# A change to a kernel

A Trainium2 kernel in Tile. Each change is traced through the code before it is run; then its result is given, and at the end why.

## The inputs

The reference program's inputs, by name, type and shape:

~~~text
x: float32 [8, 100, 512]
ctx_1024: float32 [8, 722, 512]
L0_attn_Wi: float32 [512, 512]
L0_attn_bi: float32 [512]
L0_attn_Wg: float32 [512, 512]
L0_attn_bg: float32 [512]
L0_attn_Wo: float32 [512, 512]
L0_attn_bo: float32 [512]
L0_xattn_gamma_media: float32 [512]
L0_xattn_beta_media: float32 [512]
L0_xattn_gamma_lat: float32 [512]
L0_xattn_beta_lat: float32 [512]
L0_xattn_Wq: float32 [512, 1024]
L0_xattn_bq: float32 [1024]
L0_xattn_Wkv: float32 [512, 2048]
L0_xattn_bkv: float32 [2048]
L0_xattn_Wo: float32 [1024, 512]
L0_xattn_bo: float32 [512]
L0_ffn_Wr: float32 [512, 8]
L0_ffn_br: float32 [8]
L0_ffn_W1: float32 [8, 512, 2048]
L0_ffn_W2: float32 [8, 2048, 512]
~~~

## The kernel

This version passes the check below.

~~~python
from contextlib import ExitStack
import concourse.bass as bass
import concourse.tile as tile
from concourse import mybir
from concourse.masks import make_identity
from concourse._compat import with_exitstack
F32 = mybir.dt.float32
FR = mybir.dt.float32r
F16 = mybir.dt.float16
I32 = mybir.dt.int32
U32 = mybir.dt.uint32
AF = mybir.ActivationFunctionType
ALU = mybir.AluOpType
AX = mybir.AxisListType
PSUM = bass.MemoryType.PSUM
DRAM = bass.MemoryType.DRAM
P = 128
B, TQ, D = 8, 100, 512
NT = B * TQ
KD = D // P
M = 722
S = M + TQ
NKT = 7
H, DH = 8, 128
INNER = H * DH
NE, FF = 8, 2048
EPS = 1e-5
SCALE = DH ** -0.5
ROWS = H * TQ
MANUAL = {mybir.EngineType.PE, mybir.EngineType.DVE, mybir.EngineType.Activation}
class Kern:
    def __init__(self, ctx, tc, io):
        self.tc, self.nc, self.io = tc, tc.nc, io
        nc = tc.nc
        self.const = ctx.enter_context(tc.tile_pool(name="const", bufs=1))
        self.dram = ctx.enter_context(tc.tile_pool(name="scratch", bufs=1, space=DRAM))
        self.ps = ctx.enter_context(tc.tile_pool(name="ps", bufs=2, space=PSUM))
        self.small = ctx.enter_context(tc.tile_pool(name="small", bufs=4))
        self.ident = self.const.tile([P, P], F32, name="ident")
        make_identity(nc, self.ident)
        self.nw = 0
        self.mhalf = self.const.tile([P, 8], F32, name="mhalf")
        nc.gpsimd.memset(self.mhalf, -0.5)
    def pools(self, st):
        return lambda n, bufs, side="left": st.enter_context(
            self.tc.tile_pool(name=n, bufs=bufs, side=side, reuse_waits="tile"))
    def big(self, name):
        return self.ps.tile([P, 2, 512], F32, tag="big", name=name)
    def acc(self, name):
        return self.ps.tile([P, 512], F32, tag="acc", name=name)
    def tr(self, name):
        return self.ps.tile([P, 4, P], F32, tag="tr", name=name)
    def split(self, hi, lo, src):
        self.nc.scalar.copy(hi, src)
        self.nc.vector.tensor_tensor(lo, src, hi.bitcast(F32), ALU.subtract)
    def mm3(self, out, pairs):
        n = len(pairs)
        for i, ((ah, al), (bh, bl)) in enumerate(pairs):
            self.nc.tensor.matmul(out, al, bh, start=(i == 0), stop=False)
            self.nc.tensor.matmul(out, ah, bl, start=False, stop=False)
            self.nc.tensor.matmul(out, ah, bh, start=False, stop=(i == n - 1))
    def rows_bcast(self, pool, src, n, parts, name):
        t = pool.tile([parts, n], F32, name=name)
        self.nc.sync.dma_start(t, src.rearrange("(o n) -> o n", o=1).to_broadcast([parts, n]))
        return t
    def rstd(self, out, var, n, parts):
        self.nc.vector.tensor_scalar(out, var, EPS, None, ALU.add)
        self.nc.gpsimd.tensor_tensor(out, out, self.mhalf[:parts, :n], ALU.pow)
    def stats(self, mv, src, parts):
        st = self.small.tile([P, 6], F32, tag="st", name="st")
        self.nc.vector.bn_stats(st[:parts], src)
        self.nc.vector.bn_aggr(mv, st[:parts])
    def norm(self, out, src, parts, act=False):
        mv = self.small.tile([P, 2], F32, tag="mv", name="mv")[:parts]
        r = self.small.tile([P, 1], F32, tag="r", name="r")[:parts]
        self.stats(mv, src, parts)
        self.rstd(r, mv[:, 1:2], 1, parts)
        if act:
            self.nc.vector.scalar_tensor_tensor(mv[:, 0:1], mv[:, 0:1], -1.0, r, ALU.mult, ALU.mult)
            self.nc.scalar.activation(out, src, AF.Identity, bias=mv[:, 0:1], scale=r)
        else:
            self.nc.vector.tensor_scalar(out, src, mv[:, 0:1], r, ALU.subtract, ALU.mult)
    def norm_affine(self, out, src, g, b, parts):
        mv = self.small.tile([P, 2], F32, tag="mv", name="mv")[:parts]
        r = self.small.tile([P, 1], F32, tag="r", name="r")[:parts]
        self.stats(mv, src, parts)
        self.rstd(r, mv[:, 1:2], 1, parts)
        self.nc.vector.scalar_tensor_tensor(out, src, mv[:, 0:1], g, ALU.subtract, ALU.mult)
        self.nc.vector.scalar_tensor_tensor(out, out, r, b, ALU.mult, ALU.add)
    def transpose_split(self, hi, lo, src, parts, name):
        t = self.tr(name)
        for k in range(KD):
            self.nc.tensor.transpose(t[:, k, :parts], src[:, k * P:(k + 1) * P], self.ident[:parts, :parts])
        self.split(hi, lo, t[:, :, :parts])
    def weight(self, raws, splits, src, name):
        i = self.nw
        self.nw += 1
        raw = raws[i % len(raws)].tile([P, 4, 512], F32, tag="wraw", name=name + "_raw")
        self.nc.sync.dma_start(raw, src)
        sp = splits[i % len(splits)]
        hi = sp.tile([P, 4, 512], FR, tag="whi", name=name + "_hi")
        lo = sp.tile([P, 4, 512], FR, tag="wlo", name=name + "_lo")
        self.split(hi, lo, raw)
        return hi, lo
    def phase_ab(self, cst):
        nc, tc, io = self.nc, self.tc, self.io
        self.x1d = self.dram.tile([B, TQ, D], F32, name="x1d")
        self.lnd = self.dram.tile([2, B, TQ, D], F32, name="lnd")
        self.lntd = self.dram.tile([2, B, P, KD, TQ], F32, name="lntd")
        self.qpd = [self.dram.tile([P, KD, 4, ROWS], F32, name=f"qpd{i}") for i in range(2)]
        with ExitStack() as st:
            pool = self.pools(st)
            one, t2, wp = pool("ab1", 1), pool("abt", 3), pool("abw", 3)
            a2s, ast = st.enter_context(ExitStack()), st.enter_context(ExitStack())
            a2 = self.pools(a2s)("a2", 2, "right")
            wa = self.pools(ast)("wa", 1, "right")
            def col(src, n, name):
                t = one.tile([P, n], F32, name=name)
                nc.scalar.dma_start(t, src.rearrange("(t p) -> p t", p=P), allow_slow_non_contiguous=True)
                return t
            def piece(w, et, name):
                raw = wp.tile([P, KD, 256], F32, tag="wraw", name=name + "_raw")
                nc.sync.dma_start(raw, io[w][:, et * 256:(et + 1) * 256].rearrange("(k p) e -> p k e", p=P))
                t = [wa.tile([P, KD, 256], FR, name=f"{name}_{i}") for i in range(2)]
                nc.scalar.copy(t[0], raw)
                (nc.gpsimd if name == "wg0" else nc.vector).tensor_tensor(t[1], raw, t[0].bitcast(F32), ALU.subtract)
                return t
            def weight(src, name):
                hi = wp.tile([P, 4, 512], FR, tag="whi", name=name + "_hi")
                lo = wp.tile([P, 4, 512], FR, tag="wlo", name=name + "_lo")
                for i in range(2):
                    raw = wp.tile([P, 2, 512], F32, tag="wraw", name=f"{name}_raw{i}")
                    k = slice(2 * i, 2 * i + 2)
                    nc.sync.dma_start(raw, src[:, k, :])
                    self.split(hi[:, k, :], lo[:, k, :], raw)
                return hi, lo
            xnT = [one.tile([P, KD, NT], FR, tag=f"T{i}", name=f"xnT{i}") for i in range(2)]
            def load_x(p):
                x = a2.tile([TQ, 2, D], F32, tag="x", name=f"x{p}")
                nc.sync.dma_start(x, io["x"][2 * p:2 * p + 2].rearrange("b t d -> t b d"))
                return x
            def norm_x(p, x):
                for j in range(2):
                    b = 2 * p + j
                    xn = a2.tile([TQ, D], F32, tag="xn", name=f"xn{b}")
                    self.norm(xn, x[:, j, :], TQ, act=p > 1)
                    c = slice(b * TQ, (b + 1) * TQ)
                    self.transpose_split(xnT[0][:, :, c], xnT[1][:, :, c], xn, TQ, f"xnp{b}")
            xs = [load_x(0), load_x(1)]
            bg, bi = col(io["bg"], 4, "bg"), col(io["bi"], 4, "bi")
            norm_x(0, xs[0])
            wg = [piece("WgT", 0, "wg0")]
            wi = [piece("WiT", 0, "wi0")]
            norm_x(1, xs[1])
            wg.append(piece("WgT", 1, "wg1"))
            wi.append(piece("WiT", 1, "wi1"))
            xs = [load_x(2), load_x(3)]
            wo = weight(io["WoT"].rearrange("(k p) e -> p k e", p=P), "wo")
            bq = col(io["bq"], H, "bq")
            bo = self.rows_bcast(one, io["bo"], D, TQ, "bo")
            gl = self.rows_bcast(one, io["gl"], D, TQ, "gl")
            bl = self.rows_bcast(one, io["bl"], D, TQ, "bl")
            self.gm = self.rows_bcast(self.const, io["gm"], D, P, "gm")
            self.bm = self.rows_bcast(self.const, io["bm"], D, P, "bm")
            hT = [[t2.tile([P, 2, NT], FR, tag=f"h{i}", name=f"hT{i}_{p}") for i in range(2)] for p in range(2)]
            def gates(hf, et):
                c = slice(hf * 400, hf * 400 + 400)
                e = slice(et % 2 * P, (et % 2 + 1) * P)
                pt = self.big(f"ug{hf}{et}")
                for i, w in ((1, wg[et // 2]), (0, wi[et // 2])):
                    self.mm3(pt[:, i, :400], [((w[0][:, k, e], w[1][:, k, e]), (xnT[0][:, k, c], xnT[1][:, k, c])) for k in range(KD)])
                g = a2.tile([P, 2, 400], F32, tag="g", name=f"g{hf}{et}")
                g, u = g[:, 0, :], g[:, 1, :]
                nc.scalar.activation(g, pt[:, 1, :400], AF.Sigmoid, bias=bg[:, et:et + 1])
                nc.vector.tensor_scalar(u, g, -1.0, 1.0, ALU.mult, ALU.add)
                nc.vector.scalar_tensor_tensor(u, pt[:, 0, :400], bi[:, et:et + 1], u, ALU.add, ALU.mult)
                nc.vector.memset(g.rearrange("p (b t) -> p b t", t=TQ)[:, :, 0:1], 0.0)
                h = a2.tile([P, 400], F32, tag="h", name=f"h{hf}{et}")
                nc.vector.tensor_tensor_scan(h, g, u, 0.0, ALU.mult, ALU.add)
                t = hT[et // 2]
                self.split(t[0][:, et % 2, c], t[1][:, et % 2, c], h)
            lnT = []
            def latents(b):
                if not lnT:
                    lnT.extend(one.tile([P, KD, NT], FR, tag=f"T{i}", name=f"lnT{i}") for i in range(2))
                c = slice(b * TQ, (b + 1) * TQ)
                x = a2.tile([TQ, D], F32, tag="xr", name=f"xr{b}")
                nc.sync.dma_start(x, io["x"][b])
                nc.gpsimd.tensor_tensor(x, x, bo, ALU.add)
                o = self.acc(f"o{b}")
                self.mm3(o[:TQ], [((hT[k // 2][0][:, k % 2, c], hT[k // 2][1][:, k % 2, c]), (wo[0][:, k, :], wo[1][:, k, :])) for k in range(KD)])
                nc.vector.tensor_tensor(x, x, o[:TQ], ALU.add)
                nc.sync.dma_start(self.x1d[b], x)
                y = a2.tile([TQ, D], F32, tag="y", name=f"lat{b}")
                self.norm(y, x, TQ, act=True)
                self.norm_affine(y, y, gl, bl, TQ)
                return y
            def latents2(b, y):
                c = slice(b * TQ, (b + 1) * TQ)
                self.transpose_split(lnT[0][:, :, c], lnT[1][:, :, c], y, TQ, f"lnp{b}")
                t0 = a2.tile([TQ, D], FR, tag="ln0", bufs=1, name=f"ln0_{b}")
                t1 = a2.tile([TQ, D], FR, tag="ln1", bufs=1, name=f"ln1_{b}")
                nc.scalar.copy(t0, y)
                nc.gpsimd.tensor_tensor(t1, y, t0.bitcast(F32), ALU.subtract)
                for i, t in ((0, t0), (1, t1)):
                    nc.sync.dma_start(self.lnd[i, b], t.bitcast(F32))
                    nc.sync.dma_start(self.lntd[i, b], lnT[i][:, :, c].bitcast(F32))
            wqk = {}
            qTs = {}
            def qk_weights(hh):
                cw = slice(hh * 512, hh * 512 + 512)
                wqk[hh] = (weight(io["Wq"][:, cw].rearrange("(k p) e -> p k e", p=P), f"wq{hh}"),
                           weight(io["WkT"][cw, :].rearrange("(h p) d -> p h d", p=P), f"wk{hh}"))
            def q_heads(hp, hf):
                if hf == 0:
                    qTs[hp] = [t2.tile([P, 2, NT], FR, tag=f"h{i}", name=f"qT{i}_{hp}") for i in range(2)]
                c = slice(hf * 400, hf * 400 + 400)
                w = wqk[hp // 2][0]
                pt = self.big(f"q{hp}_{hf}")
                for j in range(2):
                    e = slice((2 * hp + j) % 4 * P, ((2 * hp + j) % 4 + 1) * P)
                    self.mm3(pt[:, j, :400], [((w[0][:, k, e], w[1][:, k, e]), (lnT[0][:, k, c], lnT[1][:, k, c])) for k in range(KD)])
                for j in range(2):
                    h = 2 * hp + j
                    nc.scalar.activation(qTs[hp][0][:, j, c], pt[:, j, :400], AF.Identity, bias=bq[:, h:h + 1])
                    nc.vector.scalar_tensor_tensor(qTs[hp][1][:, j, c], pt[:, j, :400], bq[:, h:h + 1], qTs[hp][0][:, j, c].bitcast(F32), ALU.add, ALU.subtract)
            def q_keys(hp, hf):
                c = slice(hf * 400, hf * 400 + 400)
                w, q = wqk[hp // 2][1], qTs[hp]
                for dt in range(KD):
                    d = slice(dt * P, (dt + 1) * P)
                    if dt % 2:
                        pt = [self.acc(f"qp{hp}{dt}{hf}{j}") for j in range(2)]
                    else:
                        pt = self.big(f"qp{hp}{dt}{hf}")
                        pt = [pt[:, j, :] for j in range(2)]
                    stg = sp.tile([P, 4, 2, TQ], F32, tag="s", name=f"stg{hp}{dt}{hf}")
                    for j in range(2):
                        h = (2 * hp + j) % 4
                        self.mm3(pt[j][:, :400], [((w[0][:, h, d], w[1][:, h, d]), (q[0][:, j, c], q[1][:, j, c]))])
                    for j in range(2):
                        eng = nc.scalar.copy if j else nc.vector.tensor_copy
                        eng(stg[:, :, j, :], pt[j][:, :400].rearrange("p (b q) -> p b q", q=TQ))
                    nc.sync.dma_start(self.qpd[hf][:, dt, :, hp * 200:(hp + 1) * 200], stg.rearrange("p b j q -> p b (j q)"))
            gates(0, 0)
            gates(0, 1)
            norm_x(2, xs[0])
            gates(0, 2)
            norm_x(3, xs[1])
            gates(0, 3)
            ys = {}
            for b in range(4):
                gates(1, b)
                if b > 1:
                    latents2(b - 2, ys[b - 2])
                ys[b] = latents(b)
            ast.close()
            sp = pool("stg", 5)
            qk_weights(0)
            ys[4] = latents(4)
            latents2(2, ys[2])
            ys[5] = latents(5)
            latents2(3, ys[3])
            q_heads(0, 0)
            ys[6] = latents(6)
            latents2(4, ys[4])
            ys[7] = latents(7)
            q_heads(1, 0)
            latents2(5, ys[5])
            q_keys(0, 0)
            latents2(6, ys[6])
            q_keys(1, 0)
            latents2(7, ys[7])
            a2s.close()
            self.media(cst)
            self.load(0)
            q_heads(0, 1)
            q_heads(1, 1)
            q_keys(0, 1)
            qk_weights(1)
            q_heads(2, 0)
            self.prep(0, 0)
            q_keys(1, 1)
            self.prep(0, 1)
            q_heads(2, 1)
            self.prep(0, 2)
            q_keys(2, 0)
            self.prep(0, 3)
            q_heads(3, 0)
            self.prep(0, 4)
            q_keys(2, 1)
            self.prep(0, 5)
            q_heads(3, 1)
            q_keys(3, 0)
            q_keys(3, 1)
    def media(self, cst):
        pool = self.pools(cst)
        self.rawp, self.xta = pool("craw", 8, "right"), pool("cxta", 1, "right")
        self.raws, self.xts = {}, {}
    def load_rows(self, b):
        for kt in range(6):
            n = min(P, M - kt * P)
            self.raws[b, kt] = self.rawp.tile([P, D], F32, tag="raw", name=f"raw{b}_{kt}")
            self.nc.sync.dma_start(self.raws[b, kt][:n], self.io["ctx"][b, kt * P:kt * P + n, :])
    def load_latents(self, b):
        self.xts[b] = [(self.xtb if b % 2 else self.xta).tile([P, KD, S], FR, tag=f"xt{i}", name=f"xt{i}_{b}") for i in range(2)]
        for i in range(2):
            self.nc.sync.dma_start(self.xts[b][i][:, :, M:].bitcast(F32), self.lntd[i, b])
    def load(self, b):
        self.load_latents(b)
        self.load_rows(b)
    def media_norm(self, b, kt):
        n = min(P, M - kt * P)
        x = self.raws[b, kt][:n]
        self.norm_affine(x, x, self.gm[:n], self.bm[:n], n)
    def media_turn(self, b, kt):
        n = min(P, M - kt * P)
        c = slice(kt * P, kt * P + n)
        self.transpose_split(self.xts[b][0][:, :, c], self.xts[b][1][:, :, c], self.raws[b, kt][:n], n, f"xp{b}_{kt}")
    def prep(self, b, kt):
        self.media_norm(b, kt)
        self.media_turn(b, kt)
    def phase_c(self, cst):
        nc, tc, io = self.nc, self.tc, self.io
        self.otd = [self.dram.tile([P, KD, 4, ROWS], F32, name=f"otd{i}") for i in range(2)]
        with ExitStack() as st:
            pool = self.pools(st)
            ap = pool("ca", 2, "right")
            self.xtb, qp, two, xnp, one = pool("cxtb", 1), pool("cq", 3), pool("c2", 2), pool("cxn", 9), pool("c1", 1)
            self.init_slots(one)
            groups = [(0, (128, 128)), (256, (128, 128)), (512, (128, 128, 32))]
            raws, xts, xns = self.raws, self.xts, {}
            def keys(b, kt):
                if kt == 6:
                    n = S - 6 * P
                    t = xnp.tile([P, D], FR, tag="x6", bufs=2, name=f"x6_{b}")
                    nc.gpsimd.memset(t[32:64].bitcast(F32), 0.0)
                    for i in range(2):
                        nc.sync.dma_start(t[64 * i:64 * i + n].bitcast(F32), self.lnd[i, b, 6 * P - M:])
                    xns[b, kt] = t
                    return
                t = [xnp.tile([P, D], FR, tag=f"xn{i}", name=f"xn{i}_{b}_{kt}") for i in range(2)]
                xns[b, kt] = t
                n = min(P, M - kt * P)
                nc.scalar.copy(t[0][:n], raws[b, kt][:n])
                if kt == 5:
                    for i in range(2):
                        nc.sync.dma_start(t[i][n:].bitcast(F32), self.lnd[i, b, :P - n])
            def keys_low(b, kt):
                if kt < 6:
                    n = min(P, M - kt * P)
                    t = xns[b, kt]
                    nc.vector.tensor_tensor(t[1][:n], raws.pop((b, kt))[:n], t[0][:n].bitcast(F32), ALU.subtract)
            def queries(u):
                b, (r0, rows) = u // 3, groups[u % 3]
                n = sum(rows)
                raw = qp.tile([P, KD, 288], F32, tag="qraw", bufs=2, name=f"qraw{u}")
                nc.sync.dma_start(raw[:, :, :n], self.qpd[b // 4][:, :, b % 4, r0:r0 + n])
                t = qp.tile([P, KD, 576], FR, tag="q", name=f"q_{u}")
                nc.scalar.copy(t[:, :, :n], raw[:, :, :n])
                nc.vector.tensor_tensor(t[:, :, 320:], raw[:, :, :256], t[:, :, :256].bitcast(F32), ALU.subtract)
                if n > 256:
                    nc.vector.tensor_tensor(t[:, :, 288:320], raw[:, :, 256:], t[:, :, 256:288].bitcast(F32), ALU.subtract)
                return t
            class Rows:
                def __init__(me, u, j, at):
                    me.u, me.j, me.at, me.n = u, j, at, groups[u % 3][1][j]
                    me.c = slice(j * P, j * P + me.n)
                def products(me):
                    u, j, n, q, xt = me.u, me.j, me.n, qs[me.u], xts[me.u // 3]
                    sp = self.big(f"s{u}_{j}")
                    for i, (k0, k1) in enumerate(((0, 512), (512, S))):
                        o = sp[:n, i, :k1 - k0]
                        if n == P:
                            self.mm3(o, [((q[:, k, j * P:j * P + P], q[:, k, 320 + j * P:320 + j * P + P]), (xt[0][:, k, k0:k1], xt[1][:, k, k0:k1])) for k in range(KD)])
                        else:
                            both = sp[:2 * n, i, :k1 - k0]
                            nc.tensor.matmul(both, q[:, 0, 256:320], xt[0][:, 0, k0:k1], start=True, stop=False)
                            for k in range(KD):
                                nc.tensor.matmul(o, q[:, k, 256:288], xt[1][:, k, k0:k1], start=False, stop=False)
                            for k in range(1, KD):
                                nc.tensor.matmul(both, q[:, k, 256:320], xt[0][:, k, k0:k1], start=False, stop=(k == KD - 1))
                    me.s = sp.rearrange("p a c -> p (a c)")[:, :S]
                    me.a = ap.tile([P, 886], F32, tag="a", name=f"a{u}_{j}")
                    nc.gpsimd.memset(me.a[:n, S:832], 0.0)
                def fold(me):
                    n = me.n
                    nc.scalar.copy(me.a[:n, :S], me.s[n:2 * n])
                    nc.vector.tensor_tensor(me.a[:n, :S], me.s[:n], me.a[:n, :S], ALU.add)
                    me.s = me.a[:, :S]
                def max(me):
                    n = me.n
                    me.mx = self.small.tile([P, 1], F32, tag="mx", name="mx")[:n]
                    me.sm = self.small.tile([P, 1], F32, tag="sm", name="sm")[:n]
                    nc.vector.tensor_reduce(me.mx, me.s[:n], AX.X, ALU.max)
                    nc.vector.tensor_scalar(me.mx, me.mx, -SCALE, None, ALU.mult)
                def exp(me):
                    nc.scalar.activation(me.a[:me.n, :S], me.s[:me.n], AF.Exp, bias=me.mx, scale=SCALE, accum_out=me.sm)
                def divide(me):
                    n, a = me.n, me.a
                    nc.vector.reciprocal(me.sm, me.sm)
                    nc.scalar.mul(a[:n, :S], a[:n, :S], me.sm)
                    nc.gpsimd.tensor_copy(a[:n, 832:], a[:n, 6 * P:S])
                def softmax(me):
                    me.max()
                    me.exp()
                    me.divide()
                def turn(me, k0, k1):
                    n = me.n
                    me.t = self.tr(f"at{me.u}_{me.j}_{k0}")
                    if n < P:
                        me.t = me.t.rearrange("p k n -> p (k n)")[:, :NKT * n].rearrange("p (k n) -> p k n", n=n)
                    for k in range(k0, k1):
                        kp = min(P, 886 - k * P)
                        nc.tensor.transpose(me.t[:kp, k - k0, :n], me.a[:n, k * P:k * P + kp], self.ident[:n, :n])
                def put(me, k0, k1, off=0):
                    kp = min(P, 886 - k0 * P)
                    at = me.at
                    self.split(at[0][:kp, k0:k1, me.c], at[1][:kp, k0:k1, me.c], me.t[:kp, off:off + k1 - k0, :me.n])
                def turn_put(me, k0, k1):
                    me.turn(k0, k1)
                    me.put(k0, k1)
            class Values:
                def __init__(me, u, at):
                    me.u, me.at, me.b, me.n = u, at, u // 3, sum(groups[u % 3][1])
                    me.ot = two.tile([P, KD, 288], F32, tag="ot", name=f"ot{u}")
                    me.o = {}
                def products(me, dt):
                    at, n = me.at, me.n
                    d = slice(dt * P, (dt + 1) * P)
                    o = me.o[dt] = self.acc(f"o{me.u}_{dt}")[:, :n]
                    for kt in range(6):
                        x = xns[me.b, kt]
                        nc.tensor.matmul(o, x[1][:, d], at[0][:, kt, :n], start=(kt == 0), stop=False)
                        nc.tensor.matmul(o, x[0][:, d], at[1][:, kt, :n], start=False, stop=False)
                        nc.tensor.matmul(o, x[0][:, d], at[0][:, kt, :n], start=False, stop=False)
                    x = xns[me.b, 6]
                    nc.tensor.matmul(o, x[:118, d], at[0][:118, 6, :n], start=False, stop=False)
                    nc.tensor.matmul(o, x[:54, d], at[1][:54, 6, :n], start=False, stop=True)
                def copy(me, dt):
                    (nc.scalar.copy if dt % 2 else nc.vector.tensor_copy)(me.ot[:, dt, :me.n], me.o[dt])
                    if dt == KD - 1:
                        r0 = groups[me.u % 3][0]
                        nc.sync.dma_start(self.otd[me.b // 4][:, :, me.b % 4, r0:r0 + me.n], me.ot[:, :, :me.n])
            class Nothing:
                def products(me, dt):
                    pass
                copy = products
            class Norms:
                def __init__(me, u):
                    b = u // 3 + 1
                    me.tiles = [(raws[b, kt], min(P, M - kt * P)) for kt in range(u % 3 * 2, u % 3 * 2 + 2)] if b < B else []
                def stats(me):
                    if not me.tiles:
                        return
                    me.mv = self.small.tile([P, 2, 2], F32, tag="mv2", name="mv2")
                    me.r = self.small.tile([P, 2], F32, tag="r2", name="r2")
                    st = self.small.tile([P, 2, 6], F32, tag="st2", name="st2")
                    n = min(n for x, n in me.tiles)
                    for i, (x, n) in enumerate(me.tiles):
                        nc.vector.bn_stats(st[:n, i, :], x[:n])
                    for i, (x, n) in enumerate(me.tiles):
                        nc.vector.bn_aggr(me.mv[:n, i, :], st[:n, i, :])
                    if n == P:
                        self.rstd(me.r, me.mv[:, :, 1], 2, P)
                    else:
                        for i, (x, n) in enumerate(me.tiles):
                            self.rstd(me.r[:n, i:i + 1], me.mv[:n, i, 1:2], 1, n)
                def center(me):
                    for i, (x, n) in enumerate(me.tiles):
                        nc.vector.scalar_tensor_tensor(x[:n], x[:n], me.mv[:n, i, 0:1], self.gm[:n], ALU.subtract, ALU.mult)
                def scale(me):
                    for i, (x, n) in enumerate(me.tiles):
                        nc.vector.scalar_tensor_tensor(x[:n], x[:n], me.r[:n, i:i + 1], self.bm[:n], ALU.mult, ALU.add)
            def turn_media(u, i):
                b = u // 3 + 1
                if b < B:
                    self.media_turn(b, u % 3 * 2 + i)
            def unit(u, v, norm):
                b = u // 3
                if u % 3 == 0 and b + 1 < B:
                    self.load_latents(b + 1)
                if (u + 1) % 3 == 0 and b + 2 < B:
                    self.load_rows(b + 2)
                self.fill_slots(u)
                at = [two.tile([P, NKT, 288], FR, tag=f"at{i}", name=f"at{i}_{u}") for i in range(2)]
                r = [Rows(u, j, at) for j in range(len(groups[u % 3][1]))]
                kts = ((0, 1, 2), (3, 4, 5, 6), ())[u % 3]
                for kt in kts:
                    keys(b, kt)
                if u + 1 < 3 * B:
                    qs[u + 1] = queries(u + 1)
                norm.scale()
                norm = Norms(u + 1)
                r[0].products()
                r[0].softmax()
                for kt in kts:
                    keys_low(b, kt)
                r[1].products()
                if len(r) == 2:
                    r[0].turn(0, 4)
                    r[1].max()
                    r[0].put(0, 4)
                    r[1].exp()
                    r[0].turn_put(4, 6)
                    r[1].divide()
                    v.products(0)
                    r[0].turn_put(6, 7)
                    v.copy(0)
                    norm.stats()
                    v.products(1)
                    r[1].turn_put(0, 4)
                    v.copy(1)
                    r[1].turn_put(4, 6)
                    norm.center()
                    v.products(2)
                    v.copy(2)
                    r[1].turn_put(6, 7)
                    turn_media(u, 0)
                    v.products(3)
                    v.copy(3)
                else:
                    r[1].softmax()
                    r[0].turn_put(0, 4)
                    r[2].products()
                    r[0].turn_put(4, 6)
                    r[2].fold()
                    r[2].max()
                    v.products(0)
                    r[0].turn_put(6, 7)
                    r[2].exp()
                    v.copy(0)
                    r[1].turn_put(0, 4)
                    norm.stats()
                    v.products(1)
                    r[2].divide()
                    v.copy(1)
                    r[1].turn_put(4, 6)
                    norm.center()
                    v.products(2)
                    r[1].turn_put(6, 7)
                    v.copy(2)
                    turn_media(u, 0)
                    v.products(3)
                    v.copy(3)
                    r[2].turn(0, 7)
                    r[2].put(0, 6)
                    r[2].put(6, 7, 6)
                turn_media(u, 1)
                return at, norm
            qs = {0: queries(0)}
            v = Nothing()
            self.load_rows(1)
            norm = Norms(0)
            norm.stats()
            norm.center()
            with tc.manual_schedule(engines=MANUAL):
                for u in range(3 * B):
                    at, norm = unit(u, v, norm)
                    v = Values(u, at)
                for dt in range(KD):
                    v.products(dt)
                    v.copy(dt)
    def init_slots(self, one):
        nc = self.nc
        W, NO = D + 4, 6
        self.xsd = self.dram.tile([NE * P, W], F32, name="xsd")
        self.xod = self.dram.tile([NO * P, W], F32, name="xod")
        empty = one.tile([P, W], F32, name="empty")
        nc.gpsimd.memset(empty, 0.0)
        nc.gpsimd.memset(empty[:, D + 2:D + 3].bitcast(U32), 4 * NT)
        self.empty = empty
    def fill_slots(self, i):
        if i < NE:
            self.nc.sync.dma_start(self.xsd[i * P:(i + 1) * P, :], self.empty)
        elif i < NE + 6:
            self.nc.sync.dma_start(self.xod[(i - NE) * P:(i - NE + 1) * P, :], self.empty)
    def phase_de(self):
        nc, tc, io = self.nc, self.tc, self.io
        NO, W = 6, D + 4
        self.x2d = self.dram.tile([NT, D], F32, name="x2d")
        with ExitStack() as st:
            pool = self.pools(st)
            raws, splits = [], []
            for i in range(4):
                if i < 2:
                    raws.append(pool(f"er{i}", 1))
                splits.append(pool(f"es{i}", 1))
            one = pool("e1", 1)
            self.nw = 0
            eo = one.tile([1, NO], I32, name="eo")
            nov = one.tile([1, 1], I32, name="nov")
            xs = one.tile([TQ, B, W], F32, name="xs")
            slot = one.tile([TQ, B], U32, name="slot")
            self.oslot = one.tile([TQ, B], U32, name="oslot")
            wp = (raws, splits)
            more = st.enter_context(ExitStack())
            self.dense(wp, xs, slot, eo, nov, more)
            self.experts(wp, xs, slot, eo, nov)
    def dense(self, wp, xs, slot, eo, nov, more):
        nc, tc, io = self.nc, self.tc, self.io
        W, NO = D + 4, 6
        with ExitStack() as st:
            pool = self.pools(st)
            orp, op = self.pools(more)("dor", 2, "right"), self.pools(more)("dop", 2, "right")
            d1, two, small = pool("d1", 1), pool("d2", 2), self.small
            def loads(hf, hp):
                raw = orp.tile([P, KD, 4, 200], F32, tag="oraw", name=f"oraw{hf}{hp}")
                nc.sync.dma_start(raw, self.otd[hf][:, :, :, hp * 200:(hp + 1) * 200])
                return raw
            def value_weight(i):
                return self.weight(*wp, io["Wv"][:, i * 512:(i + 1) * 512].rearrange("(k p) e -> p k e", p=P), f"wv{i}")
            def out_weight(i):
                return self.weight(*wp, io["Wox"][i * 512:(i + 1) * 512, :].rearrange("(h p) d -> p h d", p=P), f"wox{i}")
            raws = {(0, 0): loads(0, 0), (0, 1): loads(0, 1)}
            wv, wo = [value_weight(0), value_weight(1)], []
            bv = d1.tile([P, H], F32, name="bv")
            nc.sync.dma_start(bv, io["bv"].rearrange("(t p) -> p t", p=P), allow_slow_non_contiguous=True)
            wr = d1.tile([P, KD, NE], F32, name="wr")
            nc.sync.dma_start(wr, io["Wr"].rearrange("(k p) e -> p k e", p=P), allow_slow_non_contiguous=True)
            box = self.rows_bcast(d1, io["box"], D, TQ, "box")
            br = self.rows_bcast(d1, io["br"], NE, TQ, "br")
            iot = d1.tile([TQ, NE], F32, name="iot")
            nc.gpsimd.iota(iot, [[1, NE]], base=0, channel_multiplier=0, allow_small_or_imprecise_dtypes=True)
            tok = d1.tile([TQ, B], U32, name="tok")
            nc.gpsimd.iota(tok, [[TQ, B]], base=0, channel_multiplier=1)
            for i in (1, 2):
                nc.gpsimd.tensor_copy(xs[:, :, D + i].bitcast(U32), tok)
            nc.gpsimd.memset(xs[:, :, D + 3], 0.0)
            tri = d1.tile([TQ, TQ], F16, name="tri")
            ones = d1.tile([TQ, TQ], F16, name="ones")
            nc.gpsimd.memset(ones, 1.0)
            nc.gpsimd.affine_select(tri, ones, [[1, TQ]], ALU.is_ge, 0.0, base=0, channel_multiplier=-1)
            oh = d1.tile([TQ, B, NE], F16, name="oh")
            cum = d1.tile([TQ, B + 1, NE], F16, name="cum")
            nc.vector.memset(cum[:, 0, :], 0.0)
            t8 = lambda n, dt=F32: d1.tile([TQ, 8], dt, name=n)
            eid, rank = t8("eid"), t8("rank")
            ovs = {}
            V = nc.vector
            def values(hf, h):
                hp, j = h // 2, h % 2
                if j == 0:
                    ovs[hf, hp] = [two.tile([P, 2, 400], FR, tag=f"ov{i}", bufs=6, name=f"ov{i}_{hf}{hp}") for i in range(2)]
                    n = 4 * hf + hp + 1
                    if 1 < n < 8:
                        raws[n // 4, n % 4] = loads(n // 4, n % 4)
                    if h in (4, 6) and hf == 0:
                        wo.append(out_weight(h // 2 - 2))
                e = slice(h % 4 * P, (h % 4 + 1) * P)
                w, ov = wv[h // 4], ovs[hf, hp]
                t = [op.tile([P, KD, 4, TQ], FR, tag=f"ot{i}", name=f"ots{i}_{hf}{h}") for i in range(2)]
                self.split(t[0], t[1], raws[hf, hp][:, :, :, j * TQ:(j + 1) * TQ])
                a = self.big(f"ov{hf}{h}")[:, 0, :400]
                f = [y.rearrange("p k b q -> p k (b q)") for y in t]
                self.mm3(a, [((w[0][:, k, e], w[1][:, k, e]), (f[0][:, k, :], f[1][:, k, :])) for k in range(KD)])
                nc.scalar.activation(ov[0][:, j, :], a, AF.Identity, bias=bv[:, h:h + 1])
                V.scalar_tensor_tensor(ov[1][:, j, :], a, bv[:, h:h + 1], ov[0][:, j, :].bitcast(F32), ALU.add, ALU.subtract)
            def project(b, between=()):
                ov = [ovs[b // 4, i] for i in range(4)]
                c = slice(b % 4 * TQ, (b % 4 + 1) * TQ)
                x = two.tile([TQ, D], F32, tag="x1", name=f"x1_{b}")
                nc.sync.dma_start(x, self.x1d[b])
                nc.gpsimd.tensor_tensor(x, x, box, ALU.add)
                a = self.big(f"ox{b}")[:TQ, 0, :]
                between = list(between)
                for h in range(H):
                    t, w = ov[h // 2], wo[h // 4]
                    for i, (m, n) in enumerate(((1, 0), (0, 1), (0, 0))):
                        nc.tensor.matmul(a, t[m][:, h % 2, c], w[n][:, h % 4, :], start=(h == i == 0), stop=(h == H - 1 and i == 2))
                    if h >= 3 and between:
                        between.pop(0)()
                for f in between:
                    f()
                V.tensor_tensor(x, x, a, ALU.add)
                nc.sync.dma_start(self.x2d[b * TQ:(b + 1) * TQ, :], x)
                self.norm(xs[:, b, :D], x, TQ)
            xrT = {}
            def turn(b):
                y = xs[:, b, :D]
                t = self.tr(f"xr{b}")
                for k in range(KD):
                    nc.tensor.transpose(t[:, k, :TQ], y[:, k * P:(k + 1) * P], self.ident[:TQ, :TQ])
                xrT[b] = two.tile([P, KD, TQ], F32, tag="xrT", name=f"xrT{b}")
                nc.scalar.copy(xrT[b], t[:, :, :TQ])
            def route(b):
                lg = self.acc(f"lg{b}")[:TQ, :NE]
                for k in range(KD):
                    nc.tensor.matmul(lg, xrT[b][:, k, :], wr[:, k, :], start=(k == 0), stop=(k == KD - 1))
                pr = small.tile([TQ, NE], F32, tag="pr", name="pr")
                V.tensor_tensor(pr, lg, br, ALU.add)
                nc.scalar.activation(pr, pr, AF.Sigmoid)
                m8 = small.tile([TQ, 8], F32, tag="m8", name="m8")
                i8 = small.tile([TQ, 8], U32, tag="i8", name="i8")
                V.max_with_indices(m8, i8, pr)
                V.tensor_copy(eid[:, b:b + 1], i8[:, 0:1])
                V.tensor_scalar(oh[:, b, :], iot, eid[:, b:b + 1], None, ALU.is_equal)
                V.tensor_tensor(cum[:, b + 1, :], cum[:, b, :], oh[:, b, :], ALU.add)
                nc.gpsimd.tensor_copy(xs[:, b, D:D + 1], m8[:, 0:1])
            def place(b):
                pk = self.acc(f"pk{b}")[:TQ, :NE]
                nc.tensor.matmul(pk, tri, oh[:, b, :], start=True, stop=False)
                nc.tensor.matmul(pk, ones, cum[:, b, :], start=False, stop=True)
                junk = small.tile([TQ, NE], F32, tag="junk", name="junk")
                far = small.tile([TQ, 1], F32, tag="far", name="far")
                r = rank[:, b:b + 1]
                V.scalar_tensor_tensor(junk, pk, -1.0, oh[:, b, :], ALU.add, ALU.mult, accum_out=r)
                V.tensor_scalar(far, r, float(P), 65536.0, ALU.is_ge, ALU.mult)
                V.scalar_tensor_tensor(far, eid[:, b:b + 1], float(P), far, ALU.mult, ALU.add)
                V.tensor_tensor(slot[:, b:b + 1], far, r, ALU.add)
                nc.gpsimd.indirect_dma_start(
                    out=self.xsd[:, :], out_offset=bass.IndirectOffsetOnAxis(ap=slot[:, b:b + 1], axis=0),
                    in_=xs[:, b, :], in_offset=None, bounds_check=NE * P - 1, oob_is_err=False)
            for h in range(H):
                values(0, h)
            steps = lambda b: [lambda: turn(b), lambda: None, lambda: route(b), lambda: None, lambda: place(b)]
            for b in range(4):
                project(b, steps(b - 1) if b else ())
                values(1, b)
            values(1, 4)
            turn(3)
            values(1, 5)
            route(3)
            values(1, 6)
            place(3)
            values(1, 7)
            more.close()
            wp[0].extend(self.pools(more)(f"er{2 + i}", 1, "right") for i in range(6))
            self.nw = 4
            for b in range(4, B):
                project(b, steps(b - 1) if b > 4 else ())
            for f in steps(B - 1):
                f()
            tot = self.acc("total")[:TQ, :NE]
            nc.tensor.matmul(tot, ones, cum[:, B, :], start=True, stop=True)
            sel = d1.tile([TQ, B, NE], F32, name="sel")
            ri, k, nb, nbi, inc, base, bt, one8, far8 = t8("ri", I32), t8("kk"), t8("nb"), t8("nbi", I32), t8("inc"), t8("base"), t8("bt"), t8("one8"), t8("far8")
            V.memset(one8, 1.0)
            V.tensor_scalar(nbi, tot, float(P - 1), None, ALU.add)
            V.tensor_scalar(nbi, nbi, 7, None, ALU.logical_shift_right)
            V.tensor_copy(nb, nbi)
            V.tensor_scalar(nb, nb, -1.0, 0.0, ALU.add, ALU.max)
            V.tensor_tensor_scan(inc, one8, nb, 0.0, ALU.mult, ALU.add)
            c6 = d1.tile([1, NO, NE], F32, name="c6")
            nc.gpsimd.iota(c6, [[1, NO], [0, NE]], base=0, channel_multiplier=0, allow_small_or_imprecise_dtypes=True)
            V.tensor_tensor(c6, inc[0:1].rearrange("p (o e) -> p o e", o=1).to_broadcast([1, NO, NE]), c6, ALU.is_le)
            ef = d1.tile([1, NO], F32, name="ef")
            V.tensor_reduce(ef, c6, AX.X, ALU.add)
            V.tensor_scalar(eo, ef, float(NE - 1), None, ALU.min)
            V.tensor_copy(nov, inc[0:1, NE - 1:NE])
            V.tensor_tensor(base, inc, nb, ALU.subtract)
            V.tensor_copy(ri, rank)
            V.tensor_scalar(ri, ri, 7, None, ALU.logical_shift_right)
            V.tensor_copy(k, ri)
            V.tensor_tensor(sel, oh, base.rearrange("p (o e) -> p o e", o=1).to_broadcast([TQ, B, NE]), ALU.mult)
            V.tensor_reduce(bt, sel, AX.X, ALU.add)
            V.scalar_tensor_tensor(bt, bt, float(P), rank, ALU.mult, ALU.add)
            V.tensor_scalar(far8, k, 0.0, 65536.0, ALU.is_equal, ALU.mult)
            V.scalar_tensor_tensor(bt, bt, -float(P), far8, ALU.add, ALU.add)
            oslot = self.oslot
            V.tensor_copy(oslot, bt)
    def experts(self, wp, xs, slot, eo, nov):
        nc, tc, io = self.nc, self.tc, self.io
        W = D + 4
        with ExitStack() as st:
            pool = self.pools(st)
            two, three = pool("x2", 2), pool("x3", 3)
            loaded = {}
            def begin(i):
                x = two.tile([P, W], F32, tag="xb", name=f"xb{i}")
                src = self.xsd[i * P:(i + 1) * P, :] if i < NE else self.xod[(i - NE) * P:(i - NE + 1) * P, :]
                nc.sync.dma_start(x, src)
                ids = x.bitcast(U32)
                res = two.tile([P, D], F32, tag="res", name=f"res{i}")
                nc.gpsimd.indirect_dma_start(
                    out=res, out_offset=None, in_=self.x2d[:, :],
                    in_offset=bass.IndirectOffsetOnAxis(ap=ids[:, D + 1:D + 2], axis=0))
                xT = [two.tile([P, KD, P], FR, tag=f"bT{j}", name=f"bT{j}_{i}") for j in range(2)]
                self.transpose_split(xT[0], xT[1], x[:, :D], P, f"bx{i}")
                return x, ids, res, xT
            def block(i, e, st, nxt):
                x, ids, res, xT = st
                w1 = io["W1"][e] if isinstance(e, int) else io["W1"][bass.ds(e, 1)].rearrange("o d f -> (o d) f")
                w2 = io["W2"][e] if isinstance(e, int) else io["W2"][bass.ds(e, 1)].rearrange("o d f -> (o d) f")
                hT, hs, out = {}, {}, None
                def turn(c):
                    t = [two.tile([P, 4, P], FR, tag=f"hT{c}{j}", bufs=1, name=f"hT{j}_{i}_{c}") for j in range(2)]
                    self.transpose_split(t[0], t[1], hs[c], P, f"hx{i}_{c}")
                    hT[c] = t
                for c in range(4):
                    w = self.weight(*wp, w1[:, c * 512:(c + 1) * 512].rearrange("(k p) f -> p k f", p=P), f"w1_{i}_{c}")
                    if c % 2 == 0:
                        a2 = self.big(f"h{i}_{c}")
                    a = a2[:, c % 2, :]
                    self.mm3(a, [((xT[0][:, k, :], xT[1][:, k, :]), (w[0][:, k, :], w[1][:, k, :])) for k in range(KD)])
                    hs[c] = three.tile([P, 512], F32, tag="h", name=f"h{i}_{c}")
                    nc.scalar.activation(hs[c], a, AF.Gelu)
                    if c:
                        turn(c - 1)
                    if c == 2 and nxt is not None:
                        out = begin(nxt)
                y = self.acc(f"y{i}")
                for c in range(4):
                    w = self.weight(*wp, w2[c * 512:(c + 1) * 512, :].rearrange("(k p) d -> p k d", p=P), f"w2_{i}_{c}")
                    if c == 1:
                        turn(3)
                    for k in range(4):
                        ah, al, bh, bl = hT[c][0][:, k, :], hT[c][1][:, k, :], w[0][:, k, :], w[1][:, k, :]
                        nc.tensor.matmul(y, al, bh, start=(c == k == 0), stop=False)
                        nc.tensor.matmul(y, ah, bl, start=False, stop=False)
                        nc.tensor.matmul(y, ah, bh, start=False, stop=(c == k == 3))
                nc.vector.scalar_tensor_tensor(res, y, x[:, D:D + 1], res, ALU.mult, ALU.add)
                nc.gpsimd.indirect_dma_start(
                    out=io["out"][:, :], out_offset=bass.IndirectOffsetOnAxis(ap=ids[:, D + 2:D + 3], axis=0),
                    in_=res, in_offset=None, bounds_check=NT - 1, oob_is_err=False)
                return out
            sp = [mybir.EngineType.SP]
            expert = lambda j: nc.values_load(eo[0:1, j:j + 1], engines=sp, min_val=0, max_val=NE - 1)
            st = begin(0)
            for i in range(NE + 2):
                if i == 1:
                    for b in range(B):
                        nc.gpsimd.indirect_dma_start(
                            out=self.xod[:, :], out_offset=bass.IndirectOffsetOnAxis(ap=self.oslot[:, b:b + 1], axis=0),
                            in_=xs[:, b, :], in_offset=None, bounds_check=6 * P - 1, oob_is_err=False)
                st = block(i, i if i < NE else expert(i - NE), st, i + 1 if i < NE + 1 else None)
            more = nc.values_load(nov[0:1, 0:1], min_val=0, max_val=6)
            with tc.If(more > 2):
                for j in range(2, 6):
                    block(NE + j, expert(j), begin(NE + j), None)
@with_exitstack
def kernel_body(ctx: ExitStack, tc: tile.TileContext, io):
    k = Kern(ctx, tc, io)
    with ExitStack() as cst:
        k.phase_ab(cst)
        k.phase_c(cst)
    k.phase_de()
    return k
def kernel(**inputs):
    import numpy as np
    import concourse.bacc as bacc
    from concourse.bass_utils import run_bass_kernel_spmd
    a = {k: np.asarray(v) for k, v in inputs.items()}
    wkv = a["L0_xattn_Wkv"]
    host = {
        "x": a["x"], "ctx": a["ctx_1024"],
        "WiT": a["L0_attn_Wi"].T, "bi": a["L0_attn_bi"],
        "WgT": a["L0_attn_Wg"].T, "bg": a["L0_attn_bg"],
        "WoT": a["L0_attn_Wo"].T, "bo": a["L0_attn_bo"],
        "gm": a["L0_xattn_gamma_media"], "bm": a["L0_xattn_beta_media"],
        "gl": a["L0_xattn_gamma_lat"], "bl": a["L0_xattn_beta_lat"],
        "Wq": a["L0_xattn_Wq"], "bq": a["L0_xattn_bq"],
        "WkT": wkv[:, :INNER].T, "Wv": wkv[:, INNER:], "bv": a["L0_xattn_bkv"][INNER:],
        "Wox": a["L0_xattn_Wo"], "box": a["L0_xattn_bo"],
        "Wr": a["L0_ffn_Wr"], "br": a["L0_ffn_br"],
        "W1": a["L0_ffn_W1"], "W2": a["L0_ffn_W2"],
    }
    nc = bacc.Bacc("TRN2", target_bir_lowering=False, num_devices=1)
    arrays, io = {}, {}
    for name, v in host.items():
        v = np.ascontiguousarray(v)
        arrays["in_" + name] = v
        io[name] = nc.dram_tensor("in_" + name, v.shape, mybir.dt.from_np(v.dtype), kind="ExternalInput").ap()
    io["out"] = nc.dram_tensor("out", (NT, D), F32, kind="ExternalOutput").ap()
    with tile.TileContext(nc) as tc:
        kernel_body(tc, io)
    r = run_bass_kernel_spmd(nc, [arrays], core_ids=[0])
    return r.results[0]["out"].reshape(B, TQ, D)
~~~

## The check

Each version is built for the chip and then run in the instruction-level simulator with its race detector on. The run must end, and the outputs must be finite and agree with the reference within bounds. A version can fail by a data race, a semaphore race, a deadlock, NaN or inf, wrong values, a read of memory that it has not written, or a refusal by the build. The simulator fills memory that was never written with NaN and refuses most reads of bytes that still belong to an earlier tile. Tile gives a tile its slot at its first write; tiles of one tag take their slots in the order in which the code first writes them, while other ready work may be reordered; a deadlock over slots is found when the kernel is built.

## Change 1, to the kernel above

~~~diff
--- before.py
+++ after.py
@@ -325,7 +325,7 @@
         self.otd = [self.dram.tile([P, KD, 4, ROWS], F32, name=f"otd{i}") for i in range(2)]
         with ExitStack() as st:
             pool = self.pools(st)
-            ap = pool("ca", 2, "right")
+            ap = pool("ca", 3, "right")
             self.xtb, qp, two, xnp, one = pool("cxtb", 1), pool("cq", 3), pool("c2", 2), pool("cxn", 9), pool("c1", 1)
             self.init_slots(one)
             groups = [(0, (128, 128)), (256, (128, 128)), (512, (128, 128, 32))]
@@ -497,56 +497,38 @@
                 for kt in kts:
                     keys_low(b, kt)
                 r[1].products()
-                if len(r) == 2:
-                    r[0].turn(0, 4)
-                    r[1].max()
-                    r[0].put(0, 4)
-                    r[1].exp()
-                    r[0].turn_put(4, 6)
-                    r[1].divide()
-                    v.products(0)
-                    r[0].turn_put(6, 7)
-                    v.copy(0)
-                    norm.stats()
-                    v.products(1)
-                    r[1].turn_put(0, 4)
-                    v.copy(1)
-                    r[1].turn_put(4, 6)
-                    norm.center()
-                    v.products(2)
-                    v.copy(2)
-                    r[1].turn_put(6, 7)
-                    turn_media(u, 0)
-                    v.products(3)
-                    v.copy(3)
-                else:
-                    r[1].softmax()
-                    r[0].turn_put(0, 4)
+                r[1].max()
+                r[1].exp()
+                r[1].divide()
+                if len(r) == 3:
                     r[2].products()
-                    r[0].turn_put(4, 6)
                     r[2].fold()
                     r[2].max()
-                    v.products(0)
-                    r[0].turn_put(6, 7)
+                v.products(0)
+                r[0].turn_put(0, 4)
+                r[0].turn_put(4, 6)
+                if len(r) == 3:
                     r[2].exp()
-                    v.copy(0)
-                    r[1].turn_put(0, 4)
-                    norm.stats()
-                    v.products(1)
                     r[2].divide()
-                    v.copy(1)
-                    r[1].turn_put(4, 6)
-                    norm.center()
-                    v.products(2)
-                    r[1].turn_put(6, 7)
-                    v.copy(2)
-                    turn_media(u, 0)
-                    v.products(3)
-                    v.copy(3)
+                v.copy(0)
+                norm.stats()
+                v.products(1)
+                r[0].turn_put(6, 7)
+                r[1].turn_put(0, 4)
+                v.copy(1)
+                norm.center()
+                v.products(2)
+                r[1].turn_put(4, 6)
+                r[1].turn_put(6, 7)
+                v.copy(2)
+                v.products(3)
+                turn_media(u, 0)
+                turn_media(u, 1)
+                v.copy(3)
+                if len(r) == 3:
                     r[2].turn(0, 7)
                     r[2].put(0, 6)
                     r[2].put(6, 7, 6)
-                turn_media(u, 1)
                 return at, norm
             qs = {0: queries(0)}
             v = Nothing()
~~~

### Trace

1. The diff, hunk by hunk.
 - `ap = pool("ca", 3, "right")`: one more slot of tag `a`, `[P, 886]` F32.
 - The two branches of `unit` become one sequence. It touches PSUM tags `big`, `tr` and `acc` (two slots each), SBUF tags `a`, `at0`, `at1`, `ot`, `mx`, `sm`, `mv2`, `r2` and `st2`, the `raws` tiles and `xts`.
 - `r[2].products/fold/max` now precede every turn of `r[0]`. `v.products(0)` precedes the turns.
 - Both `turn_media` calls sit between `v.products(3)` and `v.copy(3)`.
 - `r[2].turn(0, 7)` and its two puts now come last.

2. SBUF space, in bytes per partition, each tile rounded up to 32.
 - const: 512+32+2048+2048 = 4640.
 - small, four slots: 448×4 = 1792, counting the later router tags.
 - craw: 8×2048 = 16384. cxta: 2×13152 = 26304. cxtb: 26304.
 - ca: 3×3552 = 10656.
 - cq: 2×4608 + 3×9216 = 36864.
 - c2: 4×8064 + 2×4608 = 41472.
 - cxn: 18×2048 + 2×2048 = 40960. c1: 2064 becomes 2080.
 - Total: 207456. The Trainium skill's SBUF page gives about 208 KiB usable on trn2 (224 active less 16 of scratch). That leaves about 5,400, so it fits. `a2s.close()` precedes `media`, and the phase_ab left pools end with their `with`, so neither adds to this sum.

3. Are all pieces of work still issued once? For two rows: `r[0]` turns (0,4), (4,6), (6,7); `r[1]` turns the same three ranges; `r[1]` has max, exp, divide. `r[0].softmax()` remains in the context above. `v.products` and `v.copy` run for dt 0 to 3. `norm.stats`, `norm.center` and both media turns are present. For three rows, `r[2]` has products, fold, max, exp, divide, turn and two puts. Nothing is lost or doubled.

4. Tag `a`. PE, DVE and ACT run in the written order under `manual_schedule`, so a slot whose release is written after the next tile's first write would be a cycle. The first write is `nc.gpsimd.memset(me.a[:n, S:832], 0.0)` in `products`. Unit 2 has rows of 128, 128 and 32: a2_0, a2_1 and a2_2 are all live before `r[0].turn_put(0, 4)`. With two slots, a2_2 would wait on turns of a2_0, which PE meets only after `r[2].products()` and ACT only after `fold`: a cycle. With three slots it is free, provided unit 1's two tiles are released; their last reads are `r[0].turn_put(6, 7)` and `r[1].turn_put(6, 7)` in unit 1, written earlier. Unit 3's a3_0 takes the slot of a2_0, released by `r[0].turn_put(6, 7)`. a3_1 takes a2_1's. Unit 4's follow likewise. Unit 23 is a three-row unit like unit 2. Closed by the count of three.

5. Tag `big`, two slots. In unit 2, `r[0].products` and `r[1].products` take both. `r[2].products()` needs the slot of `s2_0`, last read by `exp` in `r[0].softmax()`, issued before. The following unit's `r[0]` needs `s2_1`, read last by `r[1].exp()`, and its `r[1]` needs `s2_2`, read last by `fold`, after which `me.s = me.a[:, :S]`. No cycle.

6. Tag `tr`, two slots. Each `turn_put` writes the transposes and then both reads of `split`, so a tile is released before the second tile after it in program order. `turn_media` has the same form. `r[2].turn(0, 7)` writes 7×32 = 224 columns of one bank; `put(0, 6)` and `put(6, 7, 6)` read them with 128 and 118 partitions, and the k=6 transpose writes `kp` = 886−768 = 118. All bytes read are written.

7. Tag `acc`, two slots. The order is products(0), copy(0), products(1), copy(1), products(2), copy(2), products(3), turns of media, copy(3). At most one is live. Do the media turns block copy(3)? They need `tr` slots only, whose puts are already written. PSUM stands at 4+2+2 = 8 banks, unchanged. ACT and VectorE may touch neighbouring banks, and the same-bank pairs inside one tile are serialised by Tile's bank tracking.

8. Does `v` read complete `at` tiles? `v` in unit u reads those of u−1. Their final puts, for u−1 = 2, are `r[2].put(0, 6)` and `r[2].put(6, 7, 6)`, issued at the end of unit 2, before unit 3. `at` has two slots: unit u's first put, `r[0].turn_put(0, 4)`, reuses the slot of u−2, last read by `v.products(3)` in unit u−1. Now `v.products(0)` of u precedes it, reading the other slot. Columns: puts cover 0–127, 128–255 and 256–287, and Values reads `:n` of 256 or 288. Closed.

9. Values also needs `xns`. In unit 1 it reads kt 0–6 of batch 0. kt 3–5 get their low part from `keys_low`, before `r[1].products()`, which is before `v.products(0)`. Slots: in unit 3, three new tiles plus six old ones make nine; unit 4's three take batch 0's, last read by unit 3's `v.products(3)`. This holds.

10. Norms and `raws`, eight slots. In unit 0, `Norms(1)` reads raws[1,2] and [1,3]; with raws[0,0..5], [1,0] and [1,1] filling eight, their loads wait on the release of raws[0,0] and [0,1]. That comes from `keys_low`, written before `r[1].products()`, while `norm.stats()` comes later. Unit 1: raws[1,4] and [1,5] need raws[0,2] (unit 0) and raws[0,3] (unit 1 `keys_low`), again before stats. Unit 2: raws[2,0] and [2,1] need raws[0,4] and [0,5], released in unit 1. In unit 3, raws[2,2..3] need raws[1,0..1], last turned in unit 0 and read by unit 3's `keys_low`. `center` follows `stats`, and `norm.scale()` comes at the next unit's head, before `turn_media` of those tiles. So the media values remain normalised and affine before being turned.

11. Does the later `turn_media` still precede its readers? Unit 2 turns raws[1,4] and [1,5] into xts[1]; unit 3's `r[0].products()` is the first reader, and PE order plus the dependence on the split cover it. The slot of xts[b+1] was last read in the last unit of b−1.

12. `small` tags, four slots. `mx` and `sm` have at most three live in a unit, and `divide` of `r[2]` is the last user, before the next unit. `mx` is read by `exp`, `sm` is written by `accum_out` in row order. `st2` lives within stats, `mv2` from stats to center, `r2` until the next `norm.scale()`: two at most.

13. The softmax of `r[2]`: `fold` writes `a[:32, :822]` in two steps, then max, then exp in place, then `divide`, whose GpSimd copy fills 832–885 from 768–821. The columns 822–831 come from the memset. `r[2].turn` reads after all of these. `exp` of `r[2]` still falls after turns of `r[0]`, a different slot. `mv`-type statistics used as scalars are ordered by Tile's semaphores.

14. Weighing. No operand is new; only order and one slot change. The riskiest access is a2_2's early memset and fold while a2_0 and a2_1 are still unturned, closed by `pool("ca", 3, "right")`, with space left by about 5.4 KiB. What remains is the uncertainty of the exact allocator limit. The forecast is a pass.

Verdict before the run: it passes the check (chance of passing: 91 in 100).

### Result

The version passed the check.

## Why change 1 passed

A near version deadlocked:

~~~text
DeadlockException: Deadlock detected!
Tile x6_2_3519 (needed by I-3520, InstMemset from kernel.py::337) is waiting for a slot of tag 'x6' of pool 'cxn' (bufs=2); all of that tag's slots are held by x6_0_1977, x6_1_2748.
Tile xt0_3_3262 (needed by I-3264, InstDMACopy from kernel.py::308) is waiting for a slot of tag 'xt0' of pool 'cxtb' (bufs=1); all of that tag's slots are held by xt0_1_1809.
Tile xt1_3_3263 (needed by I-3265, InstDMACopy from kernel.py::308) is waiting for a slot of tag 'xt1' of pool 'cxtb' (bufs=1); all of that tag's slots are held by xt1_1_1810.
[cut]
~~~

From that version to this one:

~~~diff
--- before.py
+++ after.py
@@ -326,5 +326,5 @@
         with ExitStack() as st:
             pool = self.pools(st)
-            ap = pool("ca", 2, "right")
+            ap = pool("ca", 3, "right")
             self.xtb, qp, two, xnp, one = pool("cxtb", 1), pool("cq", 3), pool("c2", 2), pool("cxn", 9), pool("c1", 1)
             self.init_slots(one)
~~~

The riskiest place is a three-row unit such as unit 2. There `r[2].products()`, `r[2].fold()` and `r[2].max()` now come before every turn of `r[0]`, so three tiles of tag `a` are live at once. `ap = pool("ca", 3, "right")` gives each a slot.

With two slots the third tile waits for the first, which is released only after `r[0].turn_put(6, 7)` has transposed it. PE can fill both `tr` slots with the (0, 4) and (4, 6) turns. The (6, 7) turn then needs a slot freed by `put(0, 4)`. That put stands after `fold` in the written order of ACT and VectorE, and `fold` waits for the third `a` tile. The cycle is closed.

In the kernel before the change two slots sufficed, because `r[0].turn_put(0, 4)` was written before `fold`, so PE could finish the (6, 7) turn.

The near version differs only in this slot count. Its printed message names `x6_2`, `xt0_3` and `xt1_3`, likely work running ahead behind the stalled engines: `x6_0` is released only by unit 3's `v.products(3)`. The `a` entry, if any, is cut. The deciding rule comes from the code: `manual_schedule(engines=MANUAL)` with finite tag slots. The near version's deadlock arose while building, so no program reached a chip.

The trace in hindsight. The forecast was right. Step 4 decided it: three live tiles of tag `a` need three slots. It was incomplete, since it left out the two `tr` slots that carry the cycle back to `put(0, 4)`. PE by itself is not held by `fold`. Step 2 recounts to 207456 bytes, with about 5,400 left. The steps on `big`, `acc`, `raws`, `xns` and `xts` hold on recount. One sentence of step 4 is false as a general rule: a release written after the next tile's first write is not by itself a cycle. That first write is a GpSimd memset, outside `MANUAL`, and in the kernel before the change it also stood before the (6, 7) turn of `r[0]`, yet two slots sufficed. The cycle needs `fold` written before `put(0, 4)`. The pass settles the allocator-limit doubt of step 14. No verdict rested on a left-out line.

To carry over. When a reorder moves a manually scheduled engine's first use of a tile ahead of the turns that release older tiles of its tag, count the live tiles. Then follow the release through the PSUM slots whose evacuation is written after that first use.
